# A change to a kernel

A Trainium2 kernel in raw Bass. Each change is traced through the code before it is run; then its result is given, and at the end why.

## The inputs

The reference program's inputs, by name, type and shape:

~~~text
L0_attn_hidden_states: float32 [8, 256, 256]
L0_attn_Wi: float32 [256, 256]
L0_attn_Wf: float32 [256, 256]
L0_attn_Wg: float32 [256, 256]
L0_attn_g_norm_weight: float32 [256]
L0_attn_Wo: float32 [256, 256]
L0_ffn_gate_w: float32 [8, 256]
L0_ffn_router_bias: float32 [8]
L0_ffn_W1: float32 [8, 256, 176]
L0_ffn_W3: float32 [8, 256, 176]
L0_ffn_W2: float32 [8, 176, 256]
L0_ffn_sw1: float32 [352, 256]
L0_ffn_sw3: float32 [352, 256]
L0_ffn_sw2: float32 [256, 352]
L1_attn_Wq: float32 [256, 256]
L1_attn_bq: float32 [256]
L1_attn_Wk: float32 [256, 256]
L1_attn_bk: float32 [256]
L1_attn_Wv: float32 [256, 256]
L1_attn_bv: float32 [256]
L1_attn_Wo: float32 [256, 256]
L1_attn_bo: float32 [256]
L1_ffn_gate_w: float32 [256, 16]
L1_ffn_expert_bias: float32 [16]
L1_ffn_shared_gate_w: float32 [256, 128]
L1_ffn_shared_up_w: float32 [256, 128]
L1_ffn_shared_down_w: float32 [128, 256]
L1_ffn_experts_gate_up: float32 [16, 256, 256]
L1_ffn_experts_down: float32 [16, 128, 256]
~~~

## The kernel

This version passes the check below. Parts that the changes do not touch are left out, as marked.

~~~python
import numpy as np
import concourse.bass as bass
from concourse import mybir
from contextlib import ExitStack
F32 = mybir.dt.float32
F16 = mybir.dt.float16
I32 = mybir.dt.int32
ALU = mybir.AluOpType
ACT = mybir.ActivationFunctionType
AX = mybir.AxisListType
P = 128
D = 256
KD = D // P
R = 8
B, S = 8, 256
BT = S // P
T = B * S
NTT = T // P
GT = 4
NG = NTT // GT
GW = GT * P
EPS = 1e-5
HEADS = 4
HD = D // HEADS
SCORE_SCALE = 0.5
BIG = 1.0e30
def turns(tiles, q):
    return len(range(q, tiles, R))
class Moe:
    def __init__(self, experts, hidden, shared):
        self.E, self.H, self.SH = experts, hidden, shared
        self.TILES = (2 * T + (P - 1) * experts) // P
        parts = -(-hidden // P)
        assert hidden % parts == 0
        self.KH = [hidden // parts] * parts
        self.KS = [min(P, shared - k) for k in range(0, shared, P)]
MOE0 = Moe(8, 176, 352)
MOE1 = Moe(16, 128, 128)
MAXE = 16
Q = 32
def macaron_kernel(nc, a, out):
    ctx = ExitStack()
    with ctx:
        def sb(name, shape, dt=F32):
            return ctx.enter_context(nc.sbuf_tensor(name, shape, dt))
        def sem(name):
            return ctx.enter_context(nc.semaphore(name))
        X = sb("X", [P, NTT, D])
        XT = sb("XT", [P, KD, T])
        XN = sb("XN", [P, NTT, D])
# ... lines 51 to 61 left out
        LAYERS = {}
# ... lines 63 to 89 left out
        ARENA = 14400
        arena = sb("arena", [P, ARENA])
        class Carve:
            def __init__(self):
                self.at = 0
# ... lines 95 to 170 left out
        xTb = c(2, KD, S)
# ... lines 172 to 175 left out
        bank = [ctx.enter_context(nc.psum_tensor(f"bank{i}", [P, 512], F32)) for i in range(8)]
        x_rows = nc.dram_tensor("slot_rows", (MOE1.TILES * P, D), F32, kind="Internal").ap()
        y_rows = {n: nc.dram_tensor(n + "_result_rows", (2 * T + L["m"].TILES * P, D), F32, kind="Internal").ap()
# ... lines 179 to 184 left out
        for n in ("f0", "h", "f1", "a"):
            if n in LAYERS:
                L = LAYERS[n]
# ... lines 188 to 202 left out
        def load_now(eng, name):
            for dst, src in dict(order)[name]:
                full = dst[tuple(slice(None) for _ in dst.shape)]
                eng.dma_start(full, src).then_inc(loads[name][0], 16)
        def loaded(eng, name):
            eng.wait_ge(*loads[name])
# ... lines 209 to 213 left out
            def __init__(self, of, start):
                self.sem, self.start = of, start
            def __call__(self, n):
                return self.sem, self.start + n
        made, left_at = {}, {}
        def count(name, total):
            if name not in made:
                made[name], left_at[name] = sem(name), 0
            got = Count(made[name], left_at[name])
            left_at[name] += total
            return got
        ROUTE_STEPS = 50
# ... lines 226 to 259 left out
        def known(j):
            return isinstance(j, int)
        def after(j, n):
            return not known(j) or j >= n
        def rounds(eng, tiles, body, more=0, ahead=None):
            ahead = ahead or (lambda j, n: None)
            turned = (tiles - 2 * R) // R
            rest = 2 * R - 2 + turned * R
            ahead(0, 2 * R - 2)
            for j in range(2 * R - 2):
                body(j, j % R, j // R)
            with eng.Fori(1, turned + 1) as i:
                ahead(R * i + R - 2, R)
                for u in range(R - 2, 2 * R - 2):
                    body(R * i + u, u % R, i + u // R)
            ahead(rest, tiles - rest)
            for j in range(rest, tiles + more):
                body(j, j % R, j // R)
        def sequences(eng, body):
            body(0, 0)
            body(1, 1)
            with eng.Fori(1, B // 2 - 1) as i:
                body(2 * i, 0)
                body(2 * i + 1, 1)
            body(B - 2, 0)
            body(B - 1, 1)
        def before(b, c):
            return (b, c - 1) if c else (b - 1, KD - 1)
        block = ctx.enter_context(nc.Block())
        @block.sync
        def _(sp):
            x_dram = a["x"].rearrange("(g t p) d -> g p t d", g=NG, p=P)
            def load_x(g):
                sp.dma_start(X[:, g * GT:(g + 1) * GT, :], x_dram[g]).then_inc(x_in[g], 16)
# ... lines 294 to 310 left out
            for n, s in enumerate(stages):
# ... lines 312 to 316 left out
                def load_rows(j, q, r):
                    if after(j, R):
                        sp.wait_ge(*s["r_xT_psum"](j - R + 1))
                    sp.dma_start(xs[q], x_rows[bass.ds(j * P, P), :]).then_inc(s["row_in"][q].sem, 16)
# ... lines 321 to 344 left out
            def scatter(dst, idx, src, done):
                pool.indirect_dma_start(out=dst, out_offset=bass.IndirectOffsetOnAxis(ap=idx, axis=0),
                                        in_=src, in_offset=None).then_inc(done.sem, 16)
            def copy_sequence(s, b):
                pool.wait_ge(*s["xT"](BT * (b + 1)))
                if b >= 2:
                    pool.wait_ge(*s["v_psum"](b - 1))
                pool.tensor_copy(xTb[:, b % 2], XT[:, :, b * S:(b + 1) * S]).then_inc(s["xTb"].sem, 1)
# ... lines 353 to 372 left out
        def _(act):
            act.wait_ge(eps_set, 1)
            def stdev(s, g):
                act.wait_ge(*s["aggr"](g + 1))
                act.activation(sd[:, bass.ds(g * GT, GT)], mv[:, bass.ds(g * GT, GT), 1], ACT.Sqrt,
                               bias=epsc[:, :]).then_inc(s["stdev"].sem, 1)
            def normalise(s, g):
                stdev(s, g)
                act.wait_ge(*s["shift"](g + 1))
                for i in range(GT * g, GT * (g + 1)):
                    act.activation(XN[:, i, :], X[:, i, :], ACT.Identity, scale=rs[:, i:i + 1],
                                   bias=shift[:, i:i + 1]).then_inc(s["xn"].sem, 1)
            def copy_xT(s, g, t, banks=2):
                act.wait_ge(*s["xT_psum"](GT * g + t + 1))
                act.activation(XT[:, :, bass.ds((GT * g + t) * P, P)],
                               bank[t % banks][:, 0:D].rearrange("p (k n) -> p k n", k=KD),
                               ACT.Copy).then_inc(s["xT"].sem, 1)
            def mixture(s):
                L = LAYERS[s["kind"]]
                m = L["m"]
                nk = len(m.KS)
                def logits(g):
                    act.wait_ge(*s["rl_psum"](g + 1))
                    act.activation(lgT, bank[6][:, 0:P], ACT.Copy).then_inc(s["rl_copied"].sem, 1)
                def shared_silu(first, end):
                    for n in range(first, end):
                        kp = m.KS[n % nk]
                        act.wait_ge(*s["up"](n + 1))
                        if n >= 2:
                            act.wait_ge(*s["hid"](n - 1))
                        act.activation(f_sg[n % 2][0:kp, :], bank[2 + n % 2][0:kp, :], ACT.Silu).then_inc(s["silu"].sem, 1)
# ... lines 404 to 412 left out
                def xT(j, q, r):
                    act.wait_ge(*s["r_xT_psum"](j + 1))
                    if after(j, 2):
                        act.wait_ge(*s["r_up"](j - 1))
                    act.activation(xsT[q % 2], bank[q % 2][:, 0:D].rearrange("p (k n) -> p k n", k=KD),
                                   ACT.Copy).then_inc(s["r_xT"].sem, 1)
                def silu(j, q, r):
                    act.wait_ge(*s["r_up"](j + 1))
                    if after(j, 2):
                        act.wait_ge(*s["r_hid"](j - 1))
                    act.activation(sg[q % 2][:, 0:m.H], bank[2 + q % 2][:, 0:m.H], ACT.Silu).then_inc(s["r_silu"].sem, 1)
                def y(j, q, r):
                    act.wait_ge(*s["r_down"](j + 1))
                    if after(j, R):
                        act.wait_ge(*s["y_out"][q](16 * r))
                    act.activation(ys[q], bank[6 + q % 2][:, 0:D], ACT.Copy).then_inc(s["r_y"].sem, 1)
                def step(j, q, r):
                    if not known(j) or j < m.TILES:
                        silu(j, q, r)
                    if not known(j) or j + 2 < m.TILES:
                        xT(j + 2, (q + 2) % R, None)
                    if after(j, 2):
                        y(j - 2, (q - 2) % R, r if q >= 2 else r - 1)
                xT(0, 0, 0)
# ... lines 437 to 461 left out
                def mean_squares(half):
                    act.wait_ge(*s["ms_psum"](2 * half + 2))
                    act.activation(g_ms[:, 2 * GT * half:2 * GT * (half + 1)], bank[1][:, 2 * GT * half:2 * GT * (half + 1)],
                                   ACT.Sqrt, scale=1.0 / D, bias=epsc[:, :]).then_inc(s["ms"].sem, 1)
                def second(g):
                    for c in range(KD):
                        n = KD * g + c
                        act.wait_ge(*s["scan"](n + 1))
                        if g:
                            act.wait_ge(*s["t"](n - KD + 1))
                        act.activation(g_so[c], g_o[c], ACT.Sigmoid).then_inc(s["so"].sem, 1)
# ... lines 473 to 485 left out
            def attention(s):
                def copy_group(g):
                    for t in range(GT):
                        copy_xT(s, g, t, banks=1)
                def queries(b, side):
                    act.wait_ge(*s["q_psum"](b + 1))
                    for c in range(KD):
                        act.activation(qT[:, side, c, :], bank[1][:, c * S:(c + 1) * S], ACT.Identity,
                                       bias=abq[:, c:c + 1]).then_inc(s["q"].sem, 1)
                def keys(b, side):
                    act.wait_ge(*s["k_psum"](b + 1))
                    for c in range(KD):
                        act.activation(kT[:, side, c, :], bank[1][:, c * S:(c + 1) * S], ACT.Identity,
                                       bias=abk[:, c:c + 1]).then_inc(s["k"].sem, 1)
                def exps(b, c):
                    for h in range(2):
                        n = HEADS * b + 2 * c + h
                        act.wait_ge(*s["nm"](n + 1))
                        if after(b, 1) or c:
                            act.wait_ge(*s["pT_psum"](n - 1))
                        for q in range(BT):
                            act.activation(pm[h][:, q, :], bank[2 + h][:, q * S:(q + 1) * S], ACT.Exp,
                                           scale=SCORE_SCALE, bias=nm[h][:, q:q + 1],
                                           accum_out=sm[h][:, q:q + 1]).then_inc(s["exp"].sem, 1)
                def copy_pT(b, c):
                    act.wait_ge(*s["pT_psum"](HEADS * b + 2 * c + 1))
                    if after(b, 1) or c:
                        act.wait_ge(*s["f_psum"](KD * b + c))
                    act.activation(pT[0], bank[4][:, :].rearrange("p (k n) -> p k n", k=2),
                                   ACT.Copy).then_inc(s["pT0"].sem, 1)
                def features(b, c, side):
                    act.wait_ge(*s["f_psum"](KD * b + c + 1))
                    act.activation(fT[:, side, c, :], bank[6][:, c * S:(c + 1) * S], ACT.Copy).then_inc(s["fT"].sem, 1)
                def step(b, side):
                    for c in range(KD):
                        pb, pc = before(b, c)
                        back = (after(b, 1) or c) and (not known(b) or pb < B)
                        if back:
                            copy_pT(pb, pc)
                        if known(b) and b < 2:
                            copy_xT(s, 2 + b, 2 * c, banks=1)
                        if not known(b) or b < B:
                            exps(b, c)
                        if c == 0 and (not known(b) or b + 1 < B):
                            queries(b + 1, 1 - side)
                        if c == 1 and (not known(b) or b + 1 < B):
                            keys(b + 1, 1 - side)
                        if back:
                            features(pb, pc, side if c else 1 - side)
                        if known(b) and b < 2:
                            copy_xT(s, 2 + b, 2 * c + 1, banks=1)
# ... lines 537 to 554 left out
        def _(pe):
            loaded(pe, "const")
            def transpose_x(s, g, t, banks=2):
                i = GT * g + t
                pe.wait_ge(*s["xn"](i + 1))
                if i >= banks:
                    pe.wait_ge(*s["xT"](i - banks + 1))
                for k in range(KD):
                    last = pe.transpose(bank[t % banks][:, k * P:(k + 1) * P], XN[:, i, k * P:(k + 1) * P], ident[:, :])
                last.then_inc(s["xT_psum"].sem, 1)
            def mixture(s):
                L = LAYERS[s["kind"]]
                m = L["m"]
                E, nk = m.E, len(m.KS)
                def logits_back(g):
                    pe.wait_ge(*s["rl_copied"](g + 1))
                    pe.transpose(bank[7][:, g * P:(g + 1) * P], lgT, ident[:, :]).then_inc(s["lg_psum"].sem, 1)
                def logits(g):
                    pe.wait_ge(*s["xT"](GT * (g + 1)))
                    for k in range(KD):
                        for t in range(GT):
                            last = pe.matmul(bank[6][t * Q:(t + 1) * Q, 0:P], L["router"][:, k, :],
                                             XT[:, k, (GT * g + t) * P:(GT * g + t + 1) * P],
                                             start=(k == 0), stop=(k == KD - 1))
                    last.then_inc(s["rl_psum"].sem, 1)
# ... lines 580 to 590 left out
                def shared_down(g):
                    pe.wait_ge(*s["hid"](nk * (g + 1)))
                    for t in range(GT):
                        i = GT * g + t
                        if i >= 2:
                            pe.wait_ge(*s["shared_added"](i - 1))
                        for c, kp in enumerate(m.KS):
                            last = pe.matmul(bank[6 + i % 2][:, 0:D], f_HT[g % 3][0:kp, c, t * P:(t + 1) * P],
                                             L["s2"][0:kp, c, :], start=(c == 0), stop=(c == nk - 1))
                        last.then_inc(s["down"].sem, 1)
# ... lines 601 to 611 left out
                def slot_tokens():
                    pe.wait_ge(*s["marks"](2))
                    for k in range(2):
                        for i in range(NTT):
                            last = pe.matmul(bank[1][:, k * m.TILES:(k + 1) * m.TILES], f_lo16[k][:, i, :],
                                             f_tok16[k][:, i, 0:m.TILES], start=(i == 0), stop=(i == NTT - 1))
                    last.then_inc(s["map_psum"].sem, 1)
# ... lines 619 to 636 left out
                def xT(j, q, r):
                    pe.wait_ge(*s["row_in"][q](16 * (r + 1)))
                    if after(j, 2):
                        pe.wait_ge(*s["r_xT"](j - 1))
                    for k in range(KD):
                        last = pe.transpose(bank[q % 2][:, k * P:(k + 1) * P], xs[q][:, k * P:(k + 1) * P], ident[:, :])
                    last.then_inc(s["r_xT_psum"].sem, 1)
                held = {}
                def experts(j, n):
                    back = 2 if after(j, 2) else 0
                    _, held["e"] = nc.values_load_multi_w_load_instructions(
                        f_eid[0:1, bass.ds(j - back, n + back)], engines=(mybir.EngineType.PE,), min_val=0, max_val=E - 1,
                        skip_runtime_bounds_check_because="the vector engine has limited them to the experts")
                    held["first"] = j if known(j) else R - 2
                    held["back"] = back
                def expert(j, q, ago):
                    at = j - held["first"] if known(j) else (q + ago - held["first"]) % R - ago
                    return held["e"][at + held["back"]]
                def up(j, q, r):
                    e = expert(j, q, 0)
                    pe.wait_ge(*s["r_xT"](j + 1))
                    if after(j, 2):
                        pe.wait_ge(*s["r_hid"](j - 1))
                    for k in range(KD):
                        last = pe.matmul(bank[2 + q % 2][:, 0:2 * m.H], xsT[q % 2][:, k, :],
                                         L["w13"][:, k, bass.ds(e, 1), :], start=(k == 0), stop=(k == KD - 1))
                    last.then_inc(s["r_up"].sem, 1)
                def hid(j, q, r):
                    pe.wait_ge(*s["r_hid"](j + 1))
                    if after(j, 2):
                        pe.wait_ge(*s["r_hT"](j - 1))
                    for k, kp in enumerate(m.KH):
                        last = pe.transpose(bank[4 + q % 2][0:kp, k * P:(k + 1) * P],
                                            hh[q % 2][:, k * kp:(k + 1) * kp], ident[:, :])
                    last.then_inc(s["r_hT_psum"].sem, 1)
                def down(j, q, r):
                    e = expert(j, q, 2)
                    pe.wait_ge(*s["r_hT"](j + 1))
                    if after(j, 2):
                        pe.wait_ge(*s["r_y"](j - 1))
                    for k, kp in enumerate(m.KH):
                        last = pe.matmul(bank[6 + q % 2][:, 0:D], hT[q % 2][0:kp, k, :],
                                         L["w2"][k][:, bass.ds(e, 1), :], start=(k == 0), stop=(k == len(m.KH) - 1))
                    last.then_inc(s["r_down"].sem, 1)
                def step(j, q, r):
                    if not known(j) or j < m.TILES:
                        up(j, q, r)
                    if not known(j) or j + 2 < m.TILES:
                        xT(j + 2, (q + 2) % R, r if q < R - 2 else r + 1)
                    if after(j, 1) and (not known(j) or j - 1 < m.TILES):
                        hid(j - 1, (q - 1) % R, None)
                    if after(j, 2):
                        down(j - 2, (q - 2) % R, None)
                loaded(pe, s["kind"] + "_experts")
# ... lines 691 to 696 left out
                def transpose_group(g):
                    for t in range(GT):
                        transpose_x(s, g, t, banks=1)
                def project(g):
                    pe.wait_ge(*s["xT"](GT * (g + 1)))
                    for c in range(KD):
                        n = KD * g + c
                        for k, (w, psum) in enumerate((("wf", s["f_psum"]), ("wi", s["i_psum"]), ("wg", s["g_psum"]))):
                            m = 3 * n + k
                            if m >= 4:
                                pe.wait_ge(*(s["in_"], s["t1"], s["gw"])[(m - 4) % 3]((m - 4) // 3 + 1))
                            for kk in range(KD):
                                last = pe.matmul(bank[2 + m % 4][:, :], hw[w][:, kk, c * P:(c + 1) * P],
                                                 XT[:, kk, g * GW:(g + 1) * GW], start=(kk == 0), stop=(kk == KD - 1))
                            last.then_inc(psum.sem, 1)
                            if g + 1 < NG and k < 2:
                                transpose_x(s, g + 1, 2 * c + k, banks=1)
                        if c == 0 and g:
                            squares(g - 1)
                def squares(g):
                    if g == 2:
                        pe.wait_ge(*s["ms"](1))
                    pe.wait_ge(*s["sq"](KD * (g + 1)))
                    for t in range(GT):
                        for c in range(KD):
                            last = pe.matmul(bank[1][:, GT * g + t:GT * g + t + 1], g_sq[:, g % 2, c, t * P:(t + 1) * P], ones[:, 0:1],
                                             start=(c == 0), stop=(c == KD - 1))
                    last.then_inc(s["ms_psum"].sem, 1)
                def project_out(g):
                    pe.wait_ge(*s["t"](KD * (g + 1)))
                    for t in range(GT):
                        i = GT * g + t
                        if i >= 2:
                            pe.wait_ge(*s["x_new"](i - 1))
                        for c in range(KD):
                            last = pe.matmul(bank[6 + t % 2][:, 0:D], g_t[:, g % 2, c, t * P:(t + 1) * P], hw["wo"][:, c, :],
                                             start=(c == 0), stop=(c == KD - 1))
                        last.then_inc(s["o_psum"].sem, 1)
                transpose_group(0)
                for g in range(NG):
                    project(g)
                    if g >= 2:
                        project_out(g - 2)
                squares(NG - 1)
                project_out(NG - 2)
                project_out(NG - 1)
            def attention(s):
                loaded(pe, "a")
                def transpose_group(g):
                    for t in range(GT):
                        transpose_x(s, g, t, banks=1)
                def project(b, w, psum):
                    for c in range(KD):
                        for k in range(KD):
                            last = pe.matmul(bank[1][:, c * S:(c + 1) * S], aw[w][:, k, c * P:(c + 1) * P],
                                             XT[:, k, bass.ds(b * S, S)], start=(k == 0), stop=(k == KD - 1))
                    last.then_inc(psum.sem, 1)
                def queries(b):
                    pe.wait_ge(*s["xT"](BT * (b + 1)))
                    if after(b, 1):
                        pe.wait_ge(*s["k"](KD * b))
                    project(b, "wq", s["q_psum"])
                def keys(b):
                    pe.wait_ge(*s["q"](KD * (b + 1)))
                    project(b, "wk", s["k_psum"])
                def values(b, side):
                    pe.wait_ge(*s["xTb"](b + 1))
                    if after(b, 3):
                        pe.wait_ge(*s["x_new"](BT * (b - 2)))
                    for t in range(BT):
                        for k in range(KD):
                            last = pe.matmul(bank[7][:, t * D:(t + 1) * D], xTb[:, side, k, t * P:(t + 1) * P],
                                             aw["wv"][:, k, :], start=(k == 0), stop=(k == KD - 1))
                    last.then_inc(s["v_psum"].sem, 1)
                def scores(b, c, side):
                    if c == 0:
                        pe.wait_ge(*s["k"](KD * (b + 1)))
                    if after(b, 1) or c:
                        pe.wait_ge(*s["exp"](BT * (HEADS * b + 2 * c)))
                    for q in range(BT):
                        for h in range(2):
                            r = slice(h * HD, (h + 1) * HD)
                            last = pe.matmul(bank[2 + h][:, q * S:(q + 1) * S], qT[r, side, c, q * P:(q + 1) * P],
                                             kT[r, side, c, :], start=True, stop=True)
                    last.then_inc(s["s_psum"].sem, 1)
                def transpose_weights(b, c):
                    for h in range(2):
                        n = HEADS * b + 2 * c + h
                        pe.wait_ge(*s["pm"](BT * (n + 1)))
                        if after(b, 1) or c:
                            pe.wait_ge(*s[f"pT{h}"](KD * b + c))
                        for k in range(BT):
                            for q in range(BT):
                                last = pe.transpose(bank[4 + h][:, k * S + q * P:k * S + (q + 1) * P],
                                                    pm[h][:, q, k * P:(k + 1) * P], ident[:, :])
                        last.then_inc(s["pT_psum"].sem, 1)
                def features(b, c, side):
                    pe.wait_ge(*s["pT0"](KD * b + c + 1))
                    pe.wait_ge(*s["pT1"](KD * b + c + 1))
                    if c == 0:
                        pe.wait_ge(*s["v"](b + 1))
                    if after(b, 1) or c:
                        pe.wait_ge(*s["fT"](KD * b + c))
                    for k in range(BT):
                        for h in range(2):
                            at = (2 * c + h) * HD
                            last = pe.matmul(bank[6][h * HD:(h + 1) * HD, c * S:(c + 1) * S], vv[:, side, k, at:at + HD],
                                             pT[h][:, k, :], start=(k == 0), stop=(k == BT - 1))
                    last.then_inc(s["f_psum"].sem, 1)
                def project_out(b, side):
                    pe.wait_ge(*s["fT"](KD * (b + 1)))
                    if not known(b) or b + 2 < B:
                        pe.wait_ge(*s["v"](b + 3))
                    else:
                        pe.wait_ge(*s["x_new"](BT * b))
                    for t in range(BT):
                        for c in range(KD):
                            last = pe.matmul(bank[7][:, t * D:(t + 1) * D], fT[:, side, c, t * P:(t + 1) * P],
                                             aw["wo"][:, c, :], start=(c == 0), stop=(c == KD - 1))
                    last.then_inc(s["o_psum"].sem, 1)
                def step(b, side):
                    for c in range(KD):
                        here = not known(b) or b < B
                        ahead = not known(b) or b + 1 < B
                        pb, pc = before(b, c)
                        back = (after(b, 1) or c) and (not known(b) or pb < B)
                        if here:
                            scores(b, c, side)
                        if back:
                            transpose_weights(pb, pc)
                        if known(b) and b < 2:
                            transpose_x(s, 2 + b, 2 * c, banks=1)
                        if ahead and c == 0:
                            queries(b + 1)
                            values(b + 1, 1 - side)
                        if ahead and c == 1:
                            keys(b + 1)
                        if c == 1 and after(b, 1):
                            project_out(b - 1, 1 - side)
                        if back:
                            features(pb, pc, side if c else 1 - side)
                        if known(b) and b < 2:
                            transpose_x(s, 2 + b, 2 * c + 1, banks=1)
                transpose_group(0)
                queries(0)
                keys(0)
                transpose_group(1)
                values(0, 0)
                sequences(pe, step)
                step(B, 0)
            for s in stages:
                if s["mixes"]:
                    mixture(s)
                elif s["kind"] == "h":
                    recurrence(s)
                else:
                    attention(s)
        @block.vector
        def _(dve):
            def x_tile(g, t):
                return X[:, bass.ds(GT * g + t, 1), :].rearrange("p a d -> p (a d)")
            def combine(s, g):
                dve.wait_ge(*s["y_in"][g](32))
                for i in range(GT * g, GT * (g + 1)):
                    dve.scalar_tensor_tensor(X[:, i, :], XN[:, i, :], wts[:, 0, i:i + 1], X[:, i, :],
                                             ALU.mult, ALU.add).then_inc(s["combined1"].sem, 1)
                for i in range(GT * g, GT * (g + 1)):
                    dve.wait_ge(*s["combined1"](i + 1))
                    dve.scalar_tensor_tensor(X[:, i, :], Y2[:, i, :], wts[:, 1, i:i + 1], X[:, i, :],
                                             ALU.mult, ALU.add).then_inc(s["x_new"].sem, 1)
            def moments(s, g):
                if s["prev"] is None:
                    dve.wait_ge(x_in[g], 16)
                else:
                    if s["prev"]["mixes"]:
                        combine(s["prev"], g)
                    dve.wait_ge(*s["prev"]["x_new"](GT * (g + 1)))
                for i in range(GT * g, GT * (g + 1)):
                    dve.bn_stats(st[:, i, :], X[:, i, :]).then_inc(s["stats"].sem, 1)
                for i in range(GT * g, GT * (g + 1)):
                    dve.wait_ge(*s["stats"](i + 1))
                    last = dve.bn_aggr(mv[:, i, :], st[:, i, :])
                last.then_inc(s["aggr"].sem, 1)
            def scales(s, g):
                span = slice(GT * g, GT * (g + 1))
                dve.wait_ge(*s["stdev"](g + 1))
                dve.reciprocal(rs[:, span], sd[:, span]).then_inc(s["rstd"].sem, 1)
                dve.wait_ge(*s["rstd"](g + 1))
                dve.scalar_tensor_tensor(shift[:, span], mv[:, span, 0], -1.0, rs[:, span],
                                         ALU.mult, ALU.mult).then_inc(s["shift"].sem, 1)
            def mixture(s):
                L = LAYERS[s["kind"]]
                m = L["m"]
                E, nk, NT = m.E, len(m.KS), m.TILES
                steps = [0]
                def chain(ins):
                    steps[0] += 1
                    ins.then_inc(s["route"].sem, 1)
                    dve.wait_ge(*s["route"](steps[0]))
                def by_expert(ap):
                    return ap[:, 0:NTT * E].rearrange("p (t e) -> p t e", e=E)
                score, sel, tmp, pos = (by_expert(x) for x in (f_score, f_sel, f_tmp, f_pos))
                oh = [by_expert(x) for x in f_oh]
                numbers = iota[:, 0:E]
                def over_experts(ap):
                    return ap.unsqueeze(2).broadcast_to((P, NTT, E))
                def choices():
                    dve.wait_ge(*s["scored"](1))
                    loaded(dve, s["kind"] + "_router")
                    chain(dve.tensor_tensor(sel, score, L["bias"][:, :].unsqueeze(1).broadcast_to((P, NTT, E)), ALU.add))
                    number = numbers.unsqueeze(1).broadcast_to((P, NTT, E))
                    for k in range(2):
                        top = f_top[:, k, :]
                        chain(dve.tensor_reduce(top, sel, AX.X, ALU.max))
                        chain(dve.tensor_tensor(tmp, sel, over_experts(top), ALU.is_equal))
                        chain(dve.scalar_tensor_tensor(tmp, number, float(E), tmp, ALU.subtract, ALU.mult))
                        chain(dve.tensor_reduce(f_sum, tmp, AX.X, ALU.min))
                        chain(dve.tensor_scalar(f_sum, f_sum, float(E), None, ALU.add))
                        chain(dve.tensor_tensor(oh[k], number, over_experts(f_sum), ALU.is_equal))
                        if k == 0:
                            chain(dve.scalar_tensor_tensor(sel, oh[0], -BIG, sel, ALU.mult, ALU.add))
                    chain(dve.memset(f_m16[:, NTT * E:(NTT + 1) * E], 0.0))
                    dve.tensor_tensor(f_m16[:, 0:NTT * E].rearrange("p (t e) -> p t e", e=E), oh[0], oh[1],
                                      ALU.add).then_inc(s["both"].sem, 1)
                def weights():
                    for k in range(2):
                        chain(dve.tensor_tensor(tmp, oh[k], score, ALU.mult))
                        chain(dve.tensor_reduce(f_top[:, k, :], tmp, AX.X, ALU.add))
                    chain(dve.tensor_tensor(f_sum, f_top[:, 0, :], f_top[:, 1, :], ALU.add))
                    if s["kind"] == "f0":
                        chain(dve.tensor_scalar(f_sum, f_sum, 1e-12, None, ALU.max))
                    else:
                        chain(dve.tensor_scalar(f_sum, f_sum, 1e-20, None, ALU.add))
                    chain(dve.reciprocal(f_sum, f_sum))
                    for k in range(2):
                        chain(dve.scalar_tensor_tensor(wts[:, k, :], f_top[:, k, :], 0.5, f_sum, ALU.mult, ALU.mult))
                def places():
                    dve.wait_ge(*s["pos_psum"](1))
                    p0 = bank[0][:, 0:NTT * E].rearrange("p (t e) -> p t e", e=E)
                    total = bank[0][:, NTT * E:(NTT + 1) * E]
                    tiles_i, tiles_f, cum, base = f_til[:, 0:E], f_tilf[:, 0:E], f_cum[:, 0:E], f_base[:, 0:E]
                    chain(dve.tensor_scalar(f_cnt[:, 0:E], total, float(P - 1), None, ALU.add))
                    chain(dve.tensor_scalar(tiles_i, f_cnt[:, 0:E], 7, None, ALU.arith_shift_right))
                    chain(dve.tensor_copy(tiles_f, tiles_i))
                    chain(dve.tensor_tensor_scan(cum, ones[:, 0:E], tiles_f, 0.0, ALU.mult, ALU.add))
                    chain(dve.tensor_tensor(base, cum, tiles_f, ALU.subtract))
                    chain(dve.tensor_scalar(base, base, float(P), None, ALU.mult))
                    chain(dve.tensor_tensor(pos, p0, base.unsqueeze(1).broadcast_to((P, NTT, E)), ALU.add))
                    for k in range(2):
                        chain(dve.tensor_tensor(tmp, oh[k], pos, ALU.mult))
                        chain(dve.tensor_reduce(f_slotf[:, k, :], tmp, AX.X, ALU.add))
                    flat = "p a b -> p (a b)"
                    si, sf = slots[:, :, :].rearrange(flat), f_slotf.rearrange(flat)
                    dve.tensor_copy(si, sf).then_inc(s["slotted"].sem, 1)
                def split_slots():
                    flat = "p a b -> p (a b)"
                    si = slots[:, :, :].rearrange(flat)
                    dve.wait_ge(*s["slotted"](1))
                    chain(dve.tensor_scalar(f_hi.rearrange(flat), si, 7, None, ALU.arith_shift_right))
                    chain(dve.tensor_scalar(f_lo.rearrange(flat), si, P - 1, None, ALU.bitwise_and))
                    chain(dve.tensor_copy(f_hif.rearrange(flat), f_hi.rearrange(flat)))
                    chain(dve.tensor_copy(f_lof.rearrange(flat), f_lo.rearrange(flat)))
                def mark(k):
                    chain(dve.tensor_tensor(f_hi16[k][:, :, 0:NT], iota[:, 0:NT].unsqueeze(1).broadcast_to((P, NTT, NT)),
                                            f_hif[:, k, :].unsqueeze(2).broadcast_to((P, NTT, NT)), ALU.is_equal))
                    chain(dve.tensor_tensor(f_tok16[k][:, :, 0:NT], f_hi16[k][:, :, 0:NT],
                                            tokens16[:, :].unsqueeze(2).broadcast_to((P, NTT, NT)), ALU.mult))
                    dve.tensor_tensor(f_lo16[k], iota[:, :].unsqueeze(1).broadcast_to((P, NTT, P)),
                                      f_lof[:, k, :].unsqueeze(2).broadcast_to((P, NTT, P)),
                                      ALU.is_equal).then_inc(s["marks"].sem, 1)
                def tile_experts():
                    ge = f_ge[:, 0:NT, 0:E]
                    chain(dve.tensor_tensor(ge, iota[0:1, 0:NT].unsqueeze(2).broadcast_to((1, NT, E)),
                                            f_cum[0:1, 0:E].unsqueeze(1).broadcast_to((1, NT, E)), ALU.is_ge))
                    chain(dve.tensor_reduce(f_eidf[:, 0:NT], ge, AX.X, ALU.add))
                    dve.tensor_scalar(f_eid[:, 0:NT], f_eidf[:, 0:NT], float(E - 1), None, ALU.min).then_inc(s["experts"].sem, 1)
                def rows():
                    dve.wait_ge(*s["map_psum"](1))
                    both = f_map[:, :, 0:NT]
                    full, empty, second = f_full[:, 0:NT], f_empty[:, 0:NT], f_second[:, 0:NT]
                    chain(dve.tensor_copy(both, bank[1][:, 0:2 * NT].rearrange("p (k j) -> p k j", k=2)))
                    chain(dve.tensor_tensor(full, both[:, 0, :], both[:, 1, :], ALU.add))
                    chain(dve.scalar_tensor_tensor(empty, full, 0.0, spare[:, 0:NT], ALU.is_equal, ALU.mult))
                    chain(dve.tensor_scalar(second, both[:, 1, :], 0.0, float(T), ALU.is_gt, ALU.mult))
                    chain(dve.scalar_tensor_tensor(full, full, -1.0, second, ALU.add, ALU.add))
                    dve.tensor_tensor(f_rows[:, 0:NT], full, empty, ALU.add).then_inc(s["rows"].sem, 1)
                def shared_hidden(first, end):
                    for n in range(first, end):
                        g, c = n // nk, n % nk
                        kp = m.KS[c]
                        dve.wait_ge(*s["silu"](n + 1))
                        if g >= 3:
                            dve.wait_ge(*s["down"](GT * (g - 2)))
                        dve.tensor_tensor(f_HT[g % 3][0:kp, c, :], f_sg[n % 2][0:kp, :], bank[4 + n % 2][0:kp, :],
                                          ALU.mult).then_inc(s["hid"].sem, 1)
                def shared_add(g):
                    for t in range(GT):
                        i = GT * g + t
                        dve.wait_ge(*s["down"](i + 1))
                        dve.scalar_tensor_tensor(X[:, i, :], bank[6 + i % 2][:, 0:D], 0.5, X[:, i, :],
                                                 ALU.mult, ALU.add).then_inc(s["shared_added"].sem, 1)
                moments(s, 0)
                moments(s, 1)
                for g in range(NG):
                    scales(s, g)
                    if g + 2 < NG:
                        moments(s, g + 2)
                choices()
                shared_hidden(0, 1)
                places()
                split_slots()
                shared_hidden(1, 3)
                for k in range(2):
                    mark(k)
                    if nk > 1:
                        shared_hidden(3 + k, 4 + k)
                tile_experts()
                if nk > 1:
                    shared_hidden(5, 3 * nk)
                shared_add(0)
                shared_hidden(3 * nk, 4 * nk)
                rows()
                weights()
                for g in range(1, NG):
                    shared_add(g)
                dve.wait_ge(*s["shared_added"](NTT))
                assert steps[0] == ROUTE_STEPS, steps
                def hid(j, q, r):
                    dve.wait_ge(*s["r_silu"](j + 1))
                    if after(j, 2):
                        dve.wait_ge(*s["r_hT_psum"](j - 1))
                    dve.tensor_tensor(hh[q % 2][:, 0:m.H], sg[q % 2][:, 0:m.H], bank[2 + q % 2][:, m.H:2 * m.H],
                                      ALU.mult).then_inc(s["r_hid"].sem, 1)
                def hidT(j, q, r):
                    dve.wait_ge(*s["r_hT_psum"](j + 1))
                    if after(j, 2):
                        dve.wait_ge(*s["r_down"](j - 1))
                    for k, kp in enumerate(m.KH):
                        last = dve.tensor_copy(hT[q % 2][0:kp, k, :], bank[4 + q % 2][0:kp, k * P:(k + 1) * P])
                    last.then_inc(s["r_hT"].sem, 1)
                def step(j, q, r):
                    if after(j, 1):
                        hidT(j - 1, (q - 1) % R, None)
                    if not known(j) or j < NT:
                        hid(j, q, r)
                rounds(dve, NT, step, more=1)
            def recurrence(s):
                def front(g):
                    for c in range(KD):
                        n = KD * g + c
                        dve.wait_ge(*s["si"](n + 1))
                        dve.tensor_tensor(g_t1[c], g_si[c], bank[2 + (3 * n + 1) % 4][:, :], ALU.mult).then_inc(s["t1"].sem, 1)
                        dve.wait_ge(*s["t1"](n + 1))
                        dve.tensor_tensor(g_t1[c], g_t1[c], g_in[c], ALU.mult).then_inc(s["t2"].sem, 1)
                        dve.wait_ge(*s["t2"](n + 1))
                        for b in range(GW // S):
                            seq = slice(b * S, (b + 1) * S)
                            last = dve.tensor_tensor_scan(g_o[c][:, seq], g_keep[c][:, seq], g_t1[c][:, seq], 0.0,
                                                          ALU.mult, ALU.add)
                        last.then_inc(s["scan"].sem, 1)
                def back(g):
                    for c in range(KD):
                        n = KD * g + c
                        dve.wait_ge(*s["so"](n + 1))
                        dve.tensor_tensor(g_so[c], g_o[c], g_so[c], ALU.mult).then_inc(s["t3"].sem, 1)
                        dve.wait_ge(*s["t3"](n + 1))
                        dve.wait_ge(*s["gw"](n + 1))
                        if g >= 2:
                            dve.wait_ge(*s["o_psum"](GT * (g - 1)))
                        dve.tensor_tensor(g_t[:, g % 2, c, :], g_so[c], g_gw[c], ALU.mult).then_inc(s["t"].sem, 1)
                def output_scales(half):
                    span = slice(2 * GT * half, 2 * GT * (half + 1))
                    dve.wait_ge(*s["ms"](half + 1))
                    dve.reciprocal(g_rms[:, span], g_ms[:, span]).then_inc(s["rms"].sem, 1)
                    dve.wait_ge(*s["rms"](half + 1))
                def add_out(s, g):
                    for i in range(GT * g, GT * (g + 1)):
                        dve.wait_ge(*s["o_psum"](i + 1))
                        dve.scalar_tensor_tensor(X[:, i, :], bank[6 + i % 2][:, 0:D], g_rms[:, i:i + 1], X[:, i, :],
                                                 ALU.mult, ALU.add).then_inc(s["x_new"].sem, 1)
                for g in range(2):
                    moments(s, g)
                    scales(s, g)
                for g in range(NG):
                    front(g)
                    if g + 2 < NG:
                        moments(s, g + 2)
                        scales(s, g + 2)
                    if g == 2:
                        output_scales(0)
                    if g >= 2:
                        add_out(s, g - 2)
                    back(g)
                output_scales(1)
                add_out(s, NG - 2)
                add_out(s, NG - 1)
            def attention(s):
                loaded(dve, "a")
                def rest(s, g):
                    scales(s, g)
                    span = slice(GT * g, GT * (g + 1))
                    dve.wait_ge(*s["xn"](GT * (g + 1)))
                    dve.tensor_tensor(X[:, span, :], X[:, span, :], abo[:, :].unsqueeze(1).broadcast_to((P, GT, D)),
                                      ALU.add).then_inc(s["bo"].sem, 1)
                def values(b, side):
                    dve.wait_ge(*s["v_psum"](b + 1))
                    if after(b, 2):
                        dve.wait_ge(*s["f_psum"](KD * (b - 1)))
                    dve.tensor_tensor(vv[:, side], bank[7][:, :].rearrange("p (t d) -> p t d", t=BT),
                                      abv[:, :].unsqueeze(1).broadcast_to((P, BT, D)), ALU.add).then_inc(s["v"].sem, 1)
                def maxima(b, c):
                    dve.wait_ge(*s["s_psum"](KD * b + c + 1))
                    for h in range(2):
                        n = HEADS * b + 2 * c + h
                        dve.tensor_reduce(mx[h], bank[2 + h][:, :].rearrange("p (q n) -> p q n", q=BT),
                                          AX.X, ALU.max).then_inc(s["mx"].sem, 1)
                        dve.wait_ge(*s["mx"](n + 1))
                        dve.tensor_scalar(nm[h], mx[h], -SCORE_SCALE, None, ALU.mult).then_inc(s["nm"].sem, 1)
                def copy_pT(b, c):
                    dve.wait_ge(*s["pT_psum"](HEADS * b + 2 * c + 2))
                    if after(b, 1) or c:
                        dve.wait_ge(*s["f_psum"](KD * b + c))
                    dve.tensor_copy(pT[1], bank[5][:, :].rearrange("p (k n) -> p k n", k=2)).then_inc(s["pT1"].sem, 1)
                def weights(b, c):
                    for h in range(2):
                        n = HEADS * b + 2 * c + h
                        dve.wait_ge(*s["exp"](BT * (n + 1)))
                        dve.reciprocal(ri[h], sm[h]).then_inc(s["ri"].sem, 1)
                        dve.wait_ge(*s["ri"](n + 1))
                        for q in range(BT):
                            dve.tensor_scalar(pm[h][:, q, :], pm[h][:, q, :], ri[h][:, q:q + 1], None,
                                              ALU.mult).then_inc(s["pm"].sem, 1)
                def add_out(b):
                    dve.wait_ge(*s["o_psum"](b + 1))
                    dve.wait_ge(*s["bo"](NG))
                    for t in range(BT):
                        x = X[:, bass.ds(BT * b + t, 1), :].rearrange("p a d -> p (a d)")
                        dve.tensor_tensor(x, bank[7][:, t * D:(t + 1) * D], x, ALU.add).then_inc(s["x_new"].sem, 1)
                def step(b, side):
                    for c in range(KD):
                        if not known(b) or b < B:
                            maxima(b, c)
                        if c == 0 and after(b, 2):
                            add_out(b - 2)
                        if c == 1 and (not known(b) or b + 1 < B):
                            values(b + 1, 1 - side)
                        pb, pc = before(b, c)
                        if (after(b, 1) or c) and (not known(b) or pb < B):
                            copy_pT(pb, pc)
                        if not known(b) or b < B:
                            weights(b, c)
                    if known(b) and b == B:
                        add_out(b - 1)
                moments(s, 0)
                moments(s, 1)
                rest(s, 0)
                rest(s, 1)
                moments(s, 2)
                values(0, 0)
                rest(s, 2)
                moments(s, 3)
                rest(s, 3)
                sequences(dve, step)
                step(B, 0)
            for s in stages:
                if s["mixes"]:
                    mixture(s)
                elif s["kind"] == "h":
                    recurrence(s)
                else:
                    attention(s)
            for g in range(NG):
                combine(stages[-1], g)
def constants():
    k = np.arange(P)
    return {
        "ident": np.eye(P, dtype=np.float32),
        "ones": np.ones((P, P), np.float32),
        "ones16": np.ones((P, P), np.float16),
        "before16": (k[:, None] < k[None, :]).astype(np.float16),
        "iota": np.broadcast_to(k.astype(np.float32), (P, P)).copy(),
        "tokens16": (1 + k[:, None] + P * np.arange(NTT)[None, :]).astype(np.float16),
        "spare": (2 * T + 1 + k[:, None] + P * np.arange(MOE1.TILES)[None, :]).astype(np.float32),
    }
def kernel(**inputs):
    import concourse.bacc as _bacc
    from concourse.bass_utils import run_bass_kernel_spmd as _run
    v = {k: np.asarray(x) for k, x in inputs.items()}
    def on_partitions(w):
        return np.ascontiguousarray(np.moveaxis(w.reshape(-1, P, *w.shape[1:]), 0, 1))
    def rows(w):
        n = -(-w.shape[0] // P)
        full = np.zeros((n * P, w.shape[1]), w.dtype)
        full[:w.shape[0]] = w
        return on_partitions(full)
    arrays = dict(constants())
    arrays["x"] = np.ascontiguousarray(v["L0_attn_hidden_states"].reshape(T, D))
    f0, f1, h, at = "L0_ffn_", "L1_ffn_", "L0_attn_", "L1_attn_"
    arrays["f0_router"] = on_partitions(v[f0 + "gate_w"].T)
    arrays["f0_bias"] = np.broadcast_to(v[f0 + "router_bias"], (P, MOE0.E)).copy()
    arrays["f0_w13"] = on_partitions(np.concatenate([v[f0 + "W1"], v[f0 + "W3"]], axis=2).transpose(1, 0, 2))
    arrays["f0_w2"] = np.ascontiguousarray(v[f0 + "W2"].transpose(1, 0, 2))
    arrays["f0_s1"] = on_partitions(v[f0 + "sw1"].T)
    arrays["f0_s3"] = on_partitions(v[f0 + "sw3"].T)
    arrays["f0_s2"] = rows(v[f0 + "sw2"].T)
    arrays["f1_router"] = on_partitions(v[f1 + "gate_w"])
    arrays["f1_bias"] = np.broadcast_to(v[f1 + "expert_bias"], (P, MOE1.E)).copy()
    arrays["f1_w13"] = on_partitions(v[f1 + "experts_gate_up"].transpose(1, 0, 2))
    arrays["f1_w2"] = np.ascontiguousarray(v[f1 + "experts_down"].transpose(1, 0, 2))
    arrays["f1_s1"] = on_partitions(v[f1 + "shared_gate_w"])
    arrays["f1_s3"] = on_partitions(v[f1 + "shared_up_w"])
    arrays["f1_s2"] = rows(v[f1 + "shared_down_w"])
    for n, src in (("wf", "Wf"), ("wi", "Wi"), ("wg", "Wg"), ("wo", "Wo")):
        arrays["h_" + n] = on_partitions(v[h + src].T)
    arrays["h_norm"] = np.ascontiguousarray(v[h + "g_norm_weight"].reshape(KD, P).T)
    for n in ("q", "k", "v", "o"):
        arrays["a_w" + n] = on_partitions(v[at + "W" + n])
    arrays["a_bq"] = np.ascontiguousarray(v[at + "bq"].reshape(KD, P).T)
    arrays["a_bk"] = np.ascontiguousarray(v[at + "bk"].reshape(KD, P).T)
    arrays["a_bv"] = np.broadcast_to(v[at + "bv"], (P, D)).copy()
    arrays["a_bo"] = np.broadcast_to(v[at + "bo"], (P, D)).copy()
    nc = _bacc.Bacc("TRN2", target_bir_lowering=False, num_devices=1)
    args = {n: nc.dram_tensor("in_" + n, x.shape, mybir.dt.from_np(x.dtype), kind="ExternalInput").ap()
            for n, x in arrays.items()}
    out = nc.dram_tensor("out_x", (T, D), F32, kind="ExternalOutput").ap()
# ... lines 1222 to 1225 left out
~~~

## The check

Each version is built for the chip and then run in the instruction-level simulator with its race detector on. The run must end, and the outputs must be finite and agree with the reference within bounds. A version can fail by a data race, a semaphore race, a deadlock, NaN or inf, wrong values, a read of memory that it has not written, or a refusal by the build. The simulator fills memory that was never written with NaN and refuses most reads of bytes that still belong to an earlier tile.

## Change 1, to the kernel above

~~~diff
--- before.py
+++ after.py
@@ -761,6 +761,8 @@
                     project(b, "wk", s["k_psum"])
                 def values(b, side):
                     pe.wait_ge(*s["xTb"](b + 1))
+                    if after(b, 1):
+                        pe.wait_ge(*s["v"](b))
                     if after(b, 3):
                         pe.wait_ge(*s["x_new"](BT * (b - 2)))
                     for t in range(BT):
@@ -864,13 +866,14 @@
                     dve.wait_ge(*s["combined1"](i + 1))
                     dve.scalar_tensor_tensor(X[:, i, :], Y2[:, i, :], wts[:, 1, i:i + 1], X[:, i, :],
                                              ALU.mult, ALU.add).then_inc(s["x_new"].sem, 1)
-            def moments(s, g):
+            def taken(s, g):
                 if s["prev"] is None:
                     dve.wait_ge(x_in[g], 16)
                 else:
                     if s["prev"]["mixes"]:
                         combine(s["prev"], g)
                     dve.wait_ge(*s["prev"]["x_new"](GT * (g + 1)))
+            def moments(s, g):
                 for i in range(GT * g, GT * (g + 1)):
                     dve.bn_stats(st[:, i, :], X[:, i, :]).then_inc(s["stats"].sem, 1)
                 for i in range(GT * g, GT * (g + 1)):
@@ -995,12 +998,14 @@
                         dve.wait_ge(*s["down"](i + 1))
                         dve.scalar_tensor_tensor(X[:, i, :], bank[6 + i % 2][:, 0:D], 0.5, X[:, i, :],
                                                  ALU.mult, ALU.add).then_inc(s["shared_added"].sem, 1)
+                taken(s, 0)
                 moments(s, 0)
-                moments(s, 1)
                 for g in range(NG):
+                    if g + 1 < NG:
+                        taken(s, g + 1)
                     scales(s, g)
-                    if g + 2 < NG:
-                        moments(s, g + 2)
+                    if g + 1 < NG:
+                        moments(s, g + 1)
                 choices()
                 shared_hidden(0, 1)
                 places()
@@ -1075,11 +1080,13 @@
                         dve.scalar_tensor_tensor(X[:, i, :], bank[6 + i % 2][:, 0:D], g_rms[:, i:i + 1], X[:, i, :],
                                                  ALU.mult, ALU.add).then_inc(s["x_new"].sem, 1)
                 for g in range(2):
+                    taken(s, g)
                     moments(s, g)
                     scales(s, g)
                 for g in range(NG):
                     front(g)
                     if g + 2 < NG:
+                        taken(s, g + 2)
                         moments(s, g + 2)
                         scales(s, g + 2)
                     if g == 2:
@@ -1093,7 +1100,6 @@
             def attention(s):
                 loaded(dve, "a")
                 def rest(s, g):
-                    scales(s, g)
                     span = slice(GT * g, GT * (g + 1))
                     dve.wait_ge(*s["xn"](GT * (g + 1)))
                     dve.tensor_tensor(X[:, span, :], X[:, span, :], abo[:, :].unsqueeze(1).broadcast_to((P, GT, D)),
@@ -1147,15 +1153,17 @@
                             weights(b, c)
                     if known(b) and b == B:
                         add_out(b - 1)
+                taken(s, 0)
                 moments(s, 0)
-                moments(s, 1)
-                rest(s, 0)
-                rest(s, 1)
-                moments(s, 2)
-                values(0, 0)
-                rest(s, 2)
-                moments(s, 3)
-                rest(s, 3)
+                for g in range(NG):
+                    if g + 1 < NG:
+                        taken(s, g + 1)
+                    scales(s, g)
+                    if g + 1 < NG:
+                        moments(s, g + 1)
+                    if g == 2:
+                        values(0, 0)
+                    rest(s, g)
                 sequences(dve, step)
                 step(B, 0)
             for s in stages:
~~~

### Trace

1. The hunks in order.
- PE attention `values(b, side)`: adds a wait on `s["v"](b)` when `after(b, 1)`. It guards bank 7.
- DVE `moments` is split: `taken(s, g)` keeps the `x_in` wait, `combine` and the `x_new` wait, and `moments` keeps `bn_stats`/`bn_aggr`. Touches X, XN, Y2, wts, st, mv.
- DVE mixture: moments run one group ahead instead of two, with `taken(g + 1)` before `scales(g)`.
- DVE recurrence: `taken` is placed before each `moments`.
- DVE `rest`: loses `scales`.
- DVE attention: the prologue becomes a loop, and `values(0, 0)` moves behind `scales(2)` and `moments(3)`.

2. Does every `moments` still follow its `taken`? Mixture calls taken 0, moments 0, then per trip taken g+1, scales g, moments g+1. Trip 3 runs only scales 3. Recurrence pairs them directly for g = 0, 1, then g + 2 = 2, 3. Attention matches mixture. Each group is taken once and measured once, so `stats` rises by 16 and `aggr` by 4 per stage, as before. `bn_stats` reads X after the wait `s["prev"]["x_new"](GT * (g + 1))`, the completion count of the last writer. Closed.

3. Does the mixture's lag of one starve ScalarE? The printed `normalise(s, g)` calls `stdev`, which waits `aggr(g + 1)`, then waits `shift(g + 1)`. Trip 0: moments 0 gives aggr 1, ScalarE gives stdev 1, scales 0 gives shift 1, and group 0 is normalised. Moments 1 then gives aggr 2. Trip 2: aggr 3 exists from trip 1, scales 2 gives shift 3. Last trip: aggr 4 was given in trip 2. At each trip `scales(g)` needs only the aggr from the trip before, so no cycle appears. The ScalarE prologue of mixture is partly left out; a `normalise` in group order is served.

4. Does `combine` collide with the normalise that overwrites XN? Combine(g) reads `XN[:, i, :]` of group g, and normalise(g) writes the same rows. Normalise(g) waits `shift(g + 1)`, issued by DVE after `scales(g)`. In the new order taken(g) precedes scales(g-1), and taken(g) waits `x_new(GT * (g + 1))`, so combine(g) has completed by then. In mixture the old order was m0 m1 s0 m2 s1 m3 s2 s3; the combines sit at the same places relative to the scales. In attention combine 2 and 3 move earlier. They need only `y_in[g](32)`, whose producer belongs to the previous stage; its lines are left out.

5. `wts` is read by combine(prev, g). The next mixture writes it in `weights()`, after all four `taken` calls on the same queue, whose completions were waited for. Closed.

6. Attention, `scales` counts. `rest` no longer calls it, the loop calls it once per g: `rstd` and `shift` still end at 4. DVE order is now t0 m0, t1 s0 m1 r0, t2 s1 m2 r1, t3 s2 m3 v r2, s3 r3. `rest(0)` waits `xn(4)`, which needs shift 1, given by s0. `rest(2)` waits `xn(12)`, which needs aggr 3 from m2 and shift 3 from s2. `rest(3)` needs aggr 4 from m3 and shift 4 from s3. `rest` writes X of group g after the stats of g were waited for, and after `xn` shows ScalarE finished reading it. `bo` ends at NG = 4.

7. Can `values(0, 0)` behind `scales(2)` hang? Scales 2 waits `stdev(3)`. ScalarE reaches it after work on groups 0 and 1, whose PE feeders (`transpose_group(0)`, `queries(0)`, `keys(0)`, `transpose_group(1)`) need no `v`. The ScalarE call order lies in the left-out lines; yet `exps` waits on `nm`, which comes from `maxima`, after every `rest`, so normalise 2 and 3 have to come before the sequences in any working order. `v_psum(1)` needs `xTb(1)`, from Pool after `xT(2)`. No cycle.

8. What did the old position of `values(0, 0)` protect? In step 0 PE issues scores(0,0), `transpose_x(s, 2, 0)`, queries(1), values(1). `values(1)` overwrites bank 7, from which DVE reads v for b = 0. Formerly the transpose's `xn(9)` needed shift 3, from a scales 2 issued after `values(0, 0)`. Now shift 3 precedes it, so that chain no longer covers the read. The Trainium skill's PSUM page says that TensorE writing while VectorE reads one bank and quadrant raises `PSUM_COLLISION`, unarbitrated. Is it guarded now? Yes: `pe.wait_ge(*s["v"](b))` with b = 1 waits for the first `v` increment, attached to that `dve.tensor_tensor` itself.

9. Can the new wait hang for later b? PE `values(b)` is issued in step b-1, c = 0, and needs v(b), from DVE `values(b - 1)` in step b-2, c = 1. That needs `v_psum(b)`, issued by PE in step b-2, and `f_psum(KD * (b - 2))`, the features of b-3, last issued by PE in step b-2, c = 0. The maxima ahead of it on DVE, (b-2, 1), needs scores issued in step b-2, c = 1. All precede the PE wait. For b = 1 the producer is the prologue call. For b = 7: v(7) comes from DVE step 5. In the `Fori` body `after` returns true and b is an expression, the form already used by `xTb(b + 1)`.

10. Other bank 7 users: `project_out(b)` still waits `v(b + 3)`, or `x_new(BT * b)` at the end; `values(b)` from b = 3 waits `x_new(BT * (b - 2))`. In step 1 values(2) precedes project_out(0), which waits v(3). Unchanged and consistent.

11. Did anything else rest on the old order? `vv[:, 0]` is written later, and PE `features` waits `v(b + 1)`. Pool's `copy_sequence` for b >= 2 waits `v_psum`, not `v`. `add_out` waits `bo(NG)`. For `mv`, `sd`, `rs` and `shift`, groups are disjoint columns. Within scales, the reciprocal result is awaited through `rstd` before use, which the Vector page's read-after-write warning asks for. No new operand or space appears.

12. Weighing: no fault was found in the printed lines. The riskiest new access is PE's `values(1)` write into bank 7 against DVE's relocated read, closed by the added `v(b)` wait. The residual doubt is the ScalarE and Pool prologue order that is left out. The forecast is a pass.

Verdict before the run: it passes the check (chance of passing: 90 in 100).

### Result

The version passed the check. It also gave the right result on a Trainium2 chip.

## Why change 1 passed

A near version failed with a data race:

~~~text
PsumBankConflict: PSUM bank conflict (core 0): DVE READ(bank7) and the earlier PE WRITE(bank7) both use PSUM bank 7, partitions 0-31, and nothing orders them: the earlier instruction is PE instruction #1664 and engine DVE is only synchronized with PE instructions through #1653.
Prior Instruction I-8730 :  PE Matmult wait:S[xTb]>=2 out=[dt.float32@bank7_set:[[512, 128], [1, 256]]] in=[dt.float32@a_wv_set:[[512, 128], [1, 256]], dt.float32@arena_set+6656:[[14400, 128], [1, 128]]] start_tensor_calc=True stop_tensor_calc=False tile_size=(128, 128) tile_position=(0, 0) 
[cut]
~~~

From that version to this one:

~~~diff
--- before.py
+++ after.py
@@ -762,4 +762,6 @@
                 def values(b, side):
                     pe.wait_ge(*s["xTb"](b + 1))
+                    if after(b, 1):
+                        pe.wait_ge(*s["v"](b))
                     if after(b, 3):
                         pe.wait_ge(*s["x_new"](BT * (b - 2)))
~~~

The easiest place to break was bank 7 at `values(1)`. In PE step 0 it follows `scores(0, 0)`, `transpose_x(s, 2, 0)` and `queries(1)`, and it overwrites the bank that DVE's `values(0, 0)` reads.

Before the change, `values(0, 0)` stood ahead of `rest(2)`, which held `scales(2)`. PE's wait for `xn(9)` in that transpose needed shift 3, so it indirectly put the DVE read first. Now `scales(2)` and `moments(3)` precede `values(0, 0)`, and shift 3 no longer covers the read.

The added `pe.wait_ge(*s["v"](b))`, at b = 1, waits for the increment attached to that DVE read. The near version differs only by lacking this guard. Its message names a bank 7 DVE READ and a PE write that carries `wait:S[xTb]>=2` and reads `a_wv`. That is `values(1)`; the reader is likely `values(0, 0)`, whose own line is cut.

The deciding rule comes from the message and the Trainium skill's PSUM page: unordered accesses by two engines to one bank and quadrant conflict. The wait adds no cycle: its producer is the prologue call for b = 1, and DVE step b - 2 afterwards.

The trace in hindsight. The forecast was right. Step 8 decided it: it found that the shift 3 chain had lost the read and that `v(1)` replaces it. The near run confirms the exposure.

Step 4 is too wide in "In the new order taken(g) precedes scales(g-1)". In recurrence, `scales(0)` comes before `taken(1)`. What holds there is `taken(g)` before `scales(g)`, which is enough for its argument.

Steps 3, 4 and 7 leaned on left-out ScalarE, producer and Pool lines; the pass settles for the simulator that their order does not hang or race, and the chip run gave the right result.

To carry over. When a reordering moves a PSUM read behind the instructions whose semaphores indirectly held back the bank's next writer, check that this writer now waits for the read's completion, by the read's own completion count or through another chain that covers the read.
